# A change to a kernel

A Trainium2 kernel in raw Bass. Each change is traced through the code before it is run; then its result is given, and at the end why.

## The inputs

From the reference program:

~~~python
kernel_name = 'mk_vit_tower_postln_d4_tok_img256_r4_f0d338'
~~~

The reference program's inputs, by name, type and shape:

~~~text
x: float32 [64, 1, 224, 224]
L0_tok_weight: float32 [1600, 64]
L0_tok_bias: float32 [64]
L0_attn_Wq: float32 [64, 64]
L0_attn_bq: float32 [64]
L0_attn_Wk: float32 [64, 64]
L0_attn_bk: float32 [64]
L0_attn_Wv: float32 [64, 64]
L0_attn_bv: float32 [64]
L0_attn_Wo: float32 [64, 64]
L0_attn_bo: float32 [64]
L0_ffn_W_gat: float32 [64, 16]
L0_ffn_att_src: float32 [4, 4]
L0_ffn_att_dst: float32 [4, 4]
L0_ffn_b_gat: float32 [16]
L0_ffn_ln_gamma: float32 [16]
L0_ffn_ln_beta: float32 [16]
L0_ffn_W1: float32 [4, 64, 128]
L0_ffn_b1: float32 [4, 128]
L0_ffn_W2: float32 [4, 128, 64]
L0_ffn_b2: float32 [4, 64]
L0_ffn_edge_index: int32 [2, 262144]
L1_attn_B_re: float32 [64, 128]
L1_attn_B_im: float32 [64, 128]
L1_attn_C_re: float32 [128, 64]
L1_attn_C_im: float32 [128, 64]
L1_attn_D: float32 [64]
L1_attn_nu: float32 [128]
L1_attn_theta: float32 [128]
L1_attn_gamma_log: float32 [128]
L1_ffn_W1: float32 [64, 256]
L1_ffn_b1: float32 [256]
L1_ffn_Wg: float32 [256, 8]
L1_ffn_bg: float32 [8]
L1_ffn_Wd: float32 [8, 256, 64]
L1_ffn_bd: float32 [8, 64]
L2_attn_Wq: float32 [64, 64]
L2_attn_bq: float32 [64]
L2_attn_Wk: float32 [64, 64]
L2_attn_bk: float32 [64]
L2_attn_Wv: float32 [64, 64]
L2_attn_bv: float32 [64]
L2_ffn_route_id: int32 [64]
L2_ffn_Wi: float32 [128, 64]
L2_ffn_bi: float32 [128]
L2_ffn_Wr: float32 [2, 16, 128, 128]
L2_ffn_br: float32 [2, 16, 128]
L2_ffn_Ws: float32 [2, 1, 128, 128]
L2_ffn_bs: float32 [2, 1, 128]
L2_ffn_Wo: float32 [64, 128]
L2_ffn_bo: float32 [64]
L3_attn_wq: float32 [8, 64, 64]
L3_attn_wk: float32 [8, 64, 64]
L3_attn_wv: float32 [8, 64, 64]
L3_attn_wo: float32 [512, 64]
L3_ffn_Wg: float32 [64, 8]
L3_ffn_bg: float32 [8]
L3_ffn_W1: float32 [8, 64, 256]
L3_ffn_b1: float32 [8, 256]
L3_ffn_W2: float32 [8, 256, 64]
L3_ffn_b2: float32 [8, 64]
~~~

## The kernel

This version passes the check below. Parts that the changes do not touch are left out, as marked.

~~~python
class Chain:
    def __init__(self, engine, done):
        self.engine, self.done, self.count = engine, done, 0
    def step(self, instruction):
        self.count += 1
        instruction.then_inc(self.done, 1)
        self.engine.wait_ge(self.done, self.count)
def vit_tower(nc, A, out, stop):
    import concourse.bass as bass
    from concourse import mybir
    from contextlib import ExitStack
    F32, BF16, I32, U32 = mybir.dt.float32, mybir.dt.bfloat16, mybir.dt.int32, mybir.dt.uint32
    ALU, ACT, AX = mybir.AluOpType, mybir.ActivationFunctionType, mybir.AxisListType
    ts, ds = bass.ts, bass.ds
    P = 128
    IMAGES, S, D = 64, 51, 64
    T = IMAGES * S
    TILES = (T + P - 1) // P
    TP = TILES * P
    BANK = 512
    PATCH_COLS, STRIDE_COLS, PATCH_ROWS, NH, NW = 25, 12, 64, 3, 17
    GROUP = 8
    GCOLS = GROUP * S
    GROUPS = IMAGES // GROUP
    CHUNKS = [(c, min(BANK, TP - c)) for c in range(0, TP, BANK)]
    EDGES = A["L0_ffn_edge_index"].shape[1]
    EC = EDGES // P
    LN_EPS = 1e-5
    top = ExitStack()
    sb = lambda name, shape, dt=F32, ctx=top: ctx.enter_context(nc.sbuf_tensor(name, shape, dt))
    stage_semaphores, serial = [], [0]
    def sem(name, ctx=top):
# ... lines 33 to 35 left out
        stage_semaphores.append(nc.alloc_semaphore("%s_%d" % (name, serial[0])))
        return stage_semaphores[-1]
    psum = top.enter_context(nc.psum_tensor("psum", [P, 8 * BANK], F32))
    def bank(k, n=1):
        return psum[:, k * BANK:(k + n) * BANK]
    tok = sb("tok", [P, TILES, D])
    feat = sb("feat", [P, TP])
    ident = sb("ident", [P, P])
    ones_col = sb("ones_col", [P, 1])
    table = nc.dram_tensor("node_table", (TP, 20), F32, kind="Internal").ap()
    W, loads = {}, {}
    def weight(part, name, shape, src):
        W[name] = sb("w_" + name, shape)
        loads.setdefault(part, []).append((W[name], src))
# ... lines 50 to 57 left out
        W[name] = take(n)
        loads.setdefault(part, []).append((W[name][0:D], src))
    def bias64(part, name, n, src):
        W[name] = take(n)
        loads.setdefault(part, []).append((W[name][D:D + 1], src))
    def row(ap):
        return ap.rearrange("(a n) -> a n", a=1)
    def column(ap):
        return ap.rearrange("(n a) -> n a", a=1)
    def spread(ap, n):
        return ap.rearrange("(a n) -> a n", a=1).broadcast_to([n, ap.shape[0]])
    tw = A["L0_tok_weight"].rearrange("(r c) o -> r c o", c=PATCH_COLS)
    W["tok"] = sb("w_tok", [P, 13, D])
# ... lines 71 to 77 left out
    W["a0o"] = sb("w_a0o", [D + 1, D])
# ... lines 79 to 83 left out
    for n in ("att_src", "att_dst", "b_gat", "ln_gamma", "ln_beta"):
        weight("gat", n, [P, 16], spread(A["L0_ffn_" + n], P))
    W["f0w1"] = take(4 * P).rearrange("p (e h) -> p e h", h=P)
# ... lines 87 to 93 stand in the diff
        padded_end[0] = 0
        for n in ("B_re", "B_im"):
            weight64("attn1", n, P, A["L1_attn_" + n])
        for n in ("C_re", "C_im"):
# ... lines 98 to 101 left out
        weight64("ffn1", "f1w1", 256, A["L1_ffn_W1"])
        weight("ffn1", "f1b1", [P, 2], A["L1_ffn_b1"])
        weight("ffn1", "f1wg", [P, 2, 8], A["L1_ffn_Wg"].rearrange("(c p) e -> p c e", p=P))
        bias64("ffn1", "f1bg", 8, row(A["L1_ffn_bg"]))
# ... lines 106 to 112 stand in the diff
        for i, n in enumerate("qkv"):
            loads["attn2"] += [(W["a2"][0:D, i], A["L2_attn_W" + n]), (W["a2b"][:, i], spread(A["L2_attn_b" + n], D))]
        weight64("ffn2", "f2wi", P, A["L2_ffn_Wi"])
        weight("ffn2", "f2bi", [P, 1], column(A["L2_ffn_bi"]))
        W["f2w"] = sb("w_f2w", [P, 2, 16, P + 1])
        weight("ffn2", "f2ws", [P, 2, P], A["L2_ffn_Ws"].rearrange("l i o -> i l o"))
# ... lines 119 to 125 stand in the diff
        loads["ffn2"].append((route[0], row(A["L2_ffn_route_id"])))
        weight("attn3", "a3q", [D, 8, D], A["L3_attn_wq"].rearrange("h e d -> e h d"))
        weight("attn3", "a3k", [D, 8, D], A["L3_attn_wk"].rearrange("h e d -> e h d"))
        weight("attn3", "a3o", [D, 8, D], A["L3_attn_wo"].rearrange("(h e) d -> e h d", e=D))
        weight64("ffn3", "f3wg", 8, A["L3_ffn_Wg"])
        loads["ffn3"].append((W["f3wg"][D:D + 1], row(A["L3_ffn_bg"])))
        W["f3w1"] = take(16 * P).rearrange("p (m h) -> p m h", h=P)
        W["f3w2"] = sb("w_f3w2", [P, 16, D])
        for e in range(8):
# ... lines 135 to 141 stand in the diff
        for part in parts:
            for tile, src in loads[part]:
                engine.dma_start(tile if isinstance(tile, bass.AP) else tile[:], src).then_inc(loaded[part], 16)
    def wait_weights(engine, part):
        engine.wait_ge(loaded[part], 16 * len(loads[part]))
# ... lines 147 to 149 left out
    SC = EC // SORTS
# ... lines 151 to 154 left out
    LOW, HIGH = 64, TP // 64
    COUNTED = 256
# ... lines 157 to 163 left out
    def tokens_and_keys():
        ctx = ExitStack()
        local = lambda name, shape, dt=F32: sb(name, shape, dt, ctx)
        mark = lambda name: sem(name, ctx)
        TG = 4
        T_GROUPS, T_COLS = IMAGES // TG, TG * S
        COUNTINGS = EC // COUNTED
# ... lines 171 to 174 left out
        lo_of, hi_of = local("lo_of", [P, EC], BF16), local("hi_of", [P, EC], BF16)
        lo_mask = local("lo_mask", [P, LOW, COUNTED], BF16)
        hi_mask = local("hi_mask", [P, 2, HIGH, COUNTED], BF16)
        top8, spare = local("top8", [P, 8]), local("spare", [1, 2])
# ... lines 179 to 181 left out
        edges_in, patches_done, gelu_done, counted, most_known, lo_ready, hi_ready, masks_used = (
            mark(n) for n in ("edges_in", "patches_done", "gelu_done", "counted", "most_known", "lo_ready", "hi_ready",
                              "masks_used"))
        dve_done, consts_done, pool_done = mark("dve_done"), mark("consts_done"), mark("pool_done")
        sort_done = [mark("sort_done") for c in range(SORTS)]
        block = ctx.enter_context(nc.Block())
# ... lines 188 to 222 left out
        def _(pe):
            def count_edges(c):
                pe.wait_ge(lo_ready, c + 1)
                pe.wait_ge(hi_ready, c + 1)
                for j in range(COUNTED):
                    mm = nc.tensor.matmul(bank(4)[0:LOW, 0:HIGH], lo_mask[:, :, j], hi_mask[:, c % 2, :, j],
# ... lines 229 to 235 stand in the diff
                    pe.wait_ge(gelu_done, g - 1)
                for k in range(13):
                    K = P if k < 12 else PATCH_ROWS
                    mm = nc.tensor.matmul(bank(g % 2)[0:D, 0:T_COLS], W["tok"][0:K, k, :],
# ... lines 240 to 249 stand in the diff
            wait_weights(act, "tok")
            for g in range(T_GROUPS):
                act.wait_ge(patches_done, g + 1)
                nc.scalar.activation(feat[0:D, g * T_COLS:(g + 1) * T_COLS], bank(g % 2)[0:D, 0:T_COLS], ACT.Gelu,
                                     bias=W["tok_b"][:, 0:1]).then_inc(gelu_done, 1)
            act.wait_ge(consts_done, 4)
        @block.vector
        def _(dve):
# ... lines 258 to 267 left out
            nc.vector.tensor_reduce(count[:], fits.rearrange("p (s c) -> p s c", s=SORTS), AX.X, ALU.add).then_inc(counted, 1)
            chain.step(nc.vector.scalar_tensor_tensor(key[:], dst, 4096.0, src, ALU.mult, ALU.add))
# ... lines 270 to 292 stand in the diff
            chain.step(nc.vector.tensor_reduce(count[:, 0:1], eights[:], AX.X, ALU.add))
            chain.step(nc.vector.tensor_scalar(trips[:], count[:, 0:1], float(DEPTH - 1), None, ALU.add))
            chain.step(nc.vector.tensor_scalar(trips[:], trips[:], 2, None, ALU.arith_shift_right))
            base = 0
            for c in range(SORTS):
                part = key[:, c * SC:(c + 1) * SC]
# ... lines 299 to 311 left out
            chain.step(nc.vector.tensor_scalar(edge_src[:], field[:], float(T - 1), None, ALU.min))
            chain.step(nc.vector.tensor_scalar(field[:], as_int[:], 12, 127, ALU.arith_shift_right, ALU.bitwise_and))
# ... lines 314 to 332 stand in the diff
        parts = (slice(0, FIRST), slice(FIRST, TILES))
        FIRST_CHUNKS, BY_ACT = FIRST * P // BANK, 4
        def wide(x, part):
            return x[:, part].rearrange("p (t a) -> p t a", a=1).broadcast_to([P, part.stop - part.start, D])
# ... lines 337 to 347 stand in the diff
                nc.vector.tensor_reduce(var[:, part], squares[:, part], AX.X, ALU.add).then_inc(var_done, 1)
            for k, part in enumerate(parts):
                dve.wait_ge(std_done, k + 1)
                nc.vector.reciprocal(mean[:, part], var[:, part]).then_inc(dve_done, 1)
                dve.wait_ge(dve_done, k + 3)
                nc.vector.tensor_tensor(tok[:, part], tok[:, part], wide(mean, part), ALU.mult).then_inc(tok_done, 1)
# ... lines 354 to 358 left out
        def _(act):
            for k, part in enumerate(parts):
                act.wait_ge(centred, k + 1)
                nc.scalar.activation(squares[:, part], tok[:, part], ACT.Square).then_inc(squared, 1)
            for k, part in enumerate(parts):
                act.wait_ge(var_done, k + 1)
                nc.scalar.activation(var[:, part], var[:, part], ACT.Sqrt, bias=eps[:, 0:1], scale=1.0 / D).then_inc(std_done, 1)
            for c in range(BY_ACT):
                start, n = CHUNKS[c]
                act.wait_ge(turned, c + 1)
                nc.scalar.copy(feat[0:D, start:start + n], bank(c)[0:D, 0:n]).then_inc(copied, 1)
        @block.tensor
        def _(pe):
            for c, (start, n) in enumerate(CHUNKS):
                if c in (0, FIRST_CHUNKS):
                    pe.wait_ge(tok_done, 1 if c == 0 else 2)
                for j in range(n // P):
# ... lines 376 to 389 stand in the diff
        mark = lambda name: sem(name, ctx)
        qT, kT = local("qT", [P, T]), local("kT", [P, T])
# ... lines 392 to 396 left out
        mixT = local("mixT", [D + 1, TP])
        proj_done, proj_copied, v_done, v_copied, m_done = (mark(n) for n in ("proj_done", "proj_copied", "v_done", "v_copied", "m_done"))
        s_done, s_read, exp_in, exp_done, p_done, pT_done, pT_copied, mix_done, mix_copied, dve_done, mixT_set, z_done = (
# ... lines 400 to 403 left out
        block = ctx.enter_context(nc.Block())
        PCH = [(c, min(BANK, T - c)) for c in range(0, T, BANK)]
        @block.tensor
        def _(pe):
# ... lines 408 to 451 left out
            for g in range(GROUPS + 1):
                if g < GROUPS:
                    scores(g)
                if g >= 1:
# ... lines 456 to 462 stand in the diff
            n_proj = 0
            for c, (start, n) in enumerate(PCH):
                for dst, b in ((qT, "a0bq"), (kT, "a0bk")):
                    act.wait_ge(proj_done, n_proj + 1)
                    nc.scalar.activation(dst[0:D, start:start + n], bank(n_proj % 2)[0:D, 0:n], ACT.Identity,
                                         bias=W[b][:, 0:1]).then_inc(proj_copied, 1)
# ... lines 469 to 491 left out
        def _(sp):
            sp.wait_ge(padded_clear, 1)
            load(sp, *[part for part in loads if part not in ("tok", "attn0", "gat", "ffn0")])
# ... lines 495 to 536 left out
        first = spare_col[:]
# ... lines 538 to 541 left out
    gates = sb("gates", [P, TILES, 8])
# ... lines 543 to 559 left out
    def graph_gates():
        ctx = ExitStack()
        local = lambda name, shape, dt=F32: sb(name, shape, dt, ctx)
        mark = lambda name: sem(name, ctx)
# ... lines 564 to 574 left out
        mark1 = lambda name: sem(name, inner)
        h_done, nodes_ready, table_ready, high_ready, high_known, dve_done1 = (
            mark1(n) for n in ("h_done", "nodes_ready", "table_ready", "high_ready", "high_known", "dve_done1"))
        block = inner.enter_context(nc.Block())
        @block.tensor
        def _(pe):
            wait_weights(pe, "gat")
            for t in range(TILES):
                mm = nc.tensor.matmul(bank(0)[:, 16 * t:16 * t + 16], feat[:, t * P:(t + 1) * P], W["gat"][:],
                                      start=True, stop=True)
            for odd in range(2):
                mm = nc.tensor.matmul(bank(1)[odd * LOW:(odd + 1) * LOW, 0:TILES], ident[0:LOW, 0:LOW],
                                      last_edges[:, odd:HIGH:2], start=True, stop=True)
            mm.then_inc(h_done, 1)
# ... lines 589 to 610 left out
        def _(pool):
            nc.gpsimd.iota(lane_index[:], [[1, P]], base=0, channel_multiplier=0,
                           allow_small_or_imprecise_dtypes=True).then_inc(high_known, 1)
            pool.wait_ge(nodes_ready, 1)
            nc.gpsimd.partition_all_reduce(high_all[:], high[:], P, bass.bass_isa.ReduceOp.max).then_inc(high_known, 1)
            pool.wait_ge(high_known, 2)
        @block.sync
        def _(sp):
            sp.wait_ge(nodes_ready, 1)
            sp.dma_start(table.rearrange("(t p) f -> p t f", p=P), nodes[:]).then_inc(table_ready, 16)
            sp.wait_ge(table_ready, 16)
            sp.dma_start(last_row[:], spread(table[T - 1], P)).then_inc(last_in, 16)
# ... lines 623 to 642 left out
        HALF = TILES // 2
        PICK_BANK = (2, 6)
        block = inner.enter_context(nc.Block())
# ... lines 646 to 735 left out
                    def step(ins, k):
                        ins.then_inc(dve_done2, 1)
                        dve.wait_ge(dve_done2, i * (DEPTH * STEPS) + (q * STEPS + k))
# ... lines 739 to 773 left out
        mean, var, eps = local3("mean", [P, TILES]), local3("var", [P, TILES]), local3("eps", [P, 1])
# ... lines 775 to 777 left out
        block = inner.enter_context(nc.Block())
# ... lines 779 to 825 left out
        def _(act):
            act.wait_ge(own_wanted, 1)
            nc.scalar.activation(own[:, 0:2], own[:, 0:2], ACT.Exp).then_inc(own_given, 1)
            act.wait_ge(std_wanted, 1)
            nc.scalar.activation(var[:], var[:], ACT.Sqrt, bias=eps[:, 0:1], scale=1.0 / 16).then_inc(std_given, 1)
            act.wait_ge(pair_wanted, 1)
            nc.scalar.activation(shared["gap"][:], shared["gap"][:], ACT.Exp).then_inc(pair_given, 1)
        inner.close()
        ctx.close()
    def experts(name, part, E, HC, w1, b1, w2, b2, z):
        ctx = ExitStack()
# ... lines 837 to 844 stand in the diff
        def _(pe):
            wait_weights(pe, part)
            done_tiles = 0
            def up(c):
                start, n = CHUNKS[c]
                for m in range(M):
                    k = c * M + m
                    if k >= 4:
                        pe.wait_ge(gelu_done, k - 3)
                    nc.tensor.matmul(bank(k % 4)[:, 0:n], w1[:, m, :], feat[:, start:start + n],
                                     start=True, stop=True).then_inc(h_done, 1)
            def down(c):
                start, n = CHUNKS[c]
                pe.wait_ge(gelu_done, (c + 1) * M)
                for j in range(n // P):
                    t = start // P + j
# ... lines 861 to 877 stand in the diff
            for c, (start, n) in enumerate(CHUNKS):
                if c >= 2:
                    act.wait_ge(y_done, CHUNKS[c - 1][0] // P)
                for m in range(M):
                    k = c * M + m
                    act.wait_ge(h_done, k + 1)
                    nc.scalar.activation(hidden[:, c % 2, m, 0:n], bank(k % 4)[:, 0:n], ACT.Gelu,
                                         bias=b1[:, m:m + 1]).then_inc(gelu_done, 1)
        @block.vector
        def _(dve):
            chain = Chain(dve, dve_done)
            for t in range(TILES):
                dve.wait_ge(y_done, t + 1)
                g = gates[:, t, 0:E].rearrange("p (e a) -> p e a", a=1).broadcast_to([P, E, D])
                nc.vector.tensor_tensor(weighed[:, t % 2], bank(4 + t % 2)[:, 0:E * D].rearrange("p (e f) -> p e f", f=D),
                                        g, ALU.mult).then_inc(y_read, 1)
                dve.wait_ge(y_read, t + 1)
# ... lines 895 to 900 stand in the diff
        ctx = ExitStack()
        z = sb("z0", [P, TILES, D], F32, ctx)
        experts("e0_", "ffn0", 4, 1, W["f0w1"], W["f0b1"], W["f0w2"], W["f0b2"], z)
        norm("n0f_", z[:].rearrange("p t f -> p (t f)"))
        ctx.close()
    def recurrent1():
        ctx = ExitStack()
        local = lambda name, shape, dt=F32: sb(name, shape, dt, ctx)
        mark = lambda name: sem(name, ctx)
# ... lines 910 to 919 left out
        c_minus = local("c_minus", [P, D])
        keep = local("keep", [P, D])
# ... lines 922 to 924 left out
        x_re, x_im = local("x_re", [P, TP]), local("x_im", [P, TP])
        (bu_done, bu_read, dve_done, pool_done, exps, sines, angles_ready, x_set, z_done, x_done) = (mark(n) for n in (
            "bu_done", "bu_read", "dve_done", "pool_done", "exps", "sines", "angles_ready", "x_set", "z_done", "x_done"))
        z = psum[:, 4 * BANK:4 * BANK + TILES * D]
        block = ctx.enter_context(nc.Block())
        @block.gpsimd
        def _(pool):
            nc.gpsimd.iota(step_no[:], [[1, S]], base=0, channel_multiplier=0,
                           allow_small_or_imprecise_dtypes=True).then_inc(pool_done, 1)
            nc.gpsimd.memset(x_re[:, T:TP], 0.0).then_inc(x_set, 1)
            nc.gpsimd.memset(x_im[:, T:TP], 0.0).then_inc(x_set, 1)
# ... lines 936 to 941 stand in the diff
                for k, w in enumerate(("B_re", "B_im")):
# ... lines 943 to 956 stand in the diff
            nc.scalar.activation(decay[:], W["nu"][:], ACT.Exp).then_inc(exps, 1)
            nc.scalar.activation(gamma[:], W["gamma_log"][:], ACT.Exp).then_inc(exps, 1)
            act.wait_ge(exps, 2)
            nc.scalar.activation(decay[:], decay[:], ACT.Exp, scale=-1.0).then_inc(exps, 1)
            act.wait_ge(angles_ready, 1)
            nc.scalar.activation(wave[:], angle[:], ACT.Sin).then_inc(sines, 1)
# ... lines 963 to 978 left out
            chain.step(nc.vector.tensor_scalar(keep[0:D], ident[0:D, 0:D], W["D"][:, 0:1], None, ALU.mult))
# ... lines 980 to 1012 left out
    def single_expert1():
        ctx = ExitStack()
        local = lambda name, shape, dt=F32: sb(name, shape, dt, ctx)
        mark = lambda name: sem(name, ctx)
        E = 8
        z = local("z1", [P, TILES, D])
        inner = ExitStack()
        local1 = lambda name, shape, dt=F32: sb(name, shape, dt, inner)
        mark1 = lambda name: sem(name, inner)
        hidden = local1("hidden1", [P, 2, TP])
# ... lines 1023 to 1030 stand in the diff
            wait_weights(pe, "ffn1")
            k = 0
            for start, n in CHUNKS:
                for c in range(2):
                    if k >= 4:
                        pe.wait_ge(gelu_done, k - 3)
                    nc.tensor.matmul(bank(k % 4)[:, 0:n], W["f1w1"][:, c * P:(c + 1) * P], feat[:, start:start + n],
                                     start=True, stop=True).then_inc(h_done, 1)
                    k += 1
            pe.wait_ge(gelu_done, k)
            for t in range(TILES):
                cols = slice(t * P, (t + 1) * P)
# ... lines 1043 to 1046 left out
            mm.then_inc(g_done, 1)
            for t in range(TILES):
                cols = slice(t * P, (t + 1) * P)
                if t >= 2:
# ... lines 1051 to 1059 stand in the diff
            k = 0
            for start, n in CHUNKS:
                for c in range(2):
                    act.wait_ge(h_done, k + 1)
                    nc.scalar.activation(hidden[:, c, start:start + n], bank(k % 4)[:, 0:n], ACT.Gelu,
                                         bias=W["f1b1"][:, c:c + 1]).then_inc(gelu_done, 1)
                    k += 1
            act.wait_ge(exp_wanted, 1)
            nc.scalar.activation(score[:], score[:], ACT.Exp).then_inc(exp_given, 1)
        @block.vector
        def _(dve):
            chain = Chain(dve, dve_done)
            dve.wait_ge(g_done, 1)
            logits = bank(6)[:, 0:TILES * E].rearrange("p (t e) -> p t e", e=E)
            chain.step(nc.vector.tensor_reduce(high[:], logits, AX.X, ALU.max))
            nc.vector.tensor_tensor(score[:], logits, per(high[:], E), ALU.subtract).then_inc(exp_wanted, 1)
            dve.wait_ge(exp_given, 1)
            chain.step(nc.vector.tensor_reduce(total[:], score[:], AX.X, ALU.add))
# ... lines 1078 to 1084 stand in the diff
                nc.vector.tensor_tensor(weighed[:, t % 2], bank(4 + t % 2).rearrange("p (e f) -> p e f", f=D), g,
                                        ALU.mult).then_inc(y_read, 1)
                dve.wait_ge(y_read, t + 1)
# ... lines 1088 to 1093 stand in the diff
        ctx.close()
    def regrouped2():
        ctx = ExitStack()
        local = lambda name, shape, dt=F32: sb(name, shape, dt, ctx)
        mark = lambda name: sem(name, ctx)
        H, HD, R = 8, 8, IMAGES
        ROWS = S * H
# ... lines 1101 to 1112 left out
        mixT = local("mixT2", [P, TP])
# ... lines 1114 to 1123 left out
        block = ctx.enter_context(nc.Block())
        @block.gpsimd
        def _(pool):
            nc.gpsimd.memset(qkv_all[R:P, 0:2], 0.0).then_inc(pad_set, 1)
            nc.gpsimd.memset(mixT[D:P, :], 0.0).then_inc(pad_set, 1)
            pool.wait_ge(pad_set, 2)
            nc.gpsimd.memset(mixT[0:D, T:TP], 0.0).then_inc(pad_set, 1)
        @block.tensor
        def _(pe):
# ... lines 1133 to 1179 left out
            for g in range(GROUPS):
                if g >= 2:
                    pe.wait_ge(t_copied, g - 1)
                for j in range(GROUP):
                    mm = nc.tensor.transpose(bank(4 + g % 2)[0:D, j * S:(j + 1) * S], mixed[:, :, g * GROUP + j],
# ... lines 1185 to 1191 stand in the diff
            nc.scalar.activation(qkv[:, 0], qkv[:, 0], ACT.Exp).then_inc(q_given, 1)
            act.wait_ge(k_wanted, 1)
# ... lines 1194 to 1204 left out
        def _(dve):
# ... lines 1206 to 1233 left out
            nc.vector.tensor_reduce(q_sum[:], q3, AX.X, ALU.add).then_inc(qs_ready, 1)
            dve.wait_ge(qs_done, 1)
            chain.step(nc.vector.reciprocal(q_scale[:], bank(1)[0:S, 0:H]))
            for h in range(H):
                dve.wait_ge(o_done, h + 1)
# ... lines 1239 to 1250 stand in the diff
        (in_done, in_read, dve_done, ready, staged, one_done, one_read, two_done, two_read, pad_set, z_done,
         passed, dve_passed) = (mark(n) for n in (
             "in_done", "in_read", "dve_done", "ready", "staged", "one_done", "one_read", "two_done", "two_read", "pad_set",
# ... lines 1254 to 1263 stand in the diff
            wait_weights(dve, "ffn2")
            for l in range(2):
                shared_w = W["f2ws"][:, l].rearrange("p (a o) -> p a o", a=1).broadcast_to([P, 16, P])
# ... lines 1267 to 1271 left out
            with dve.Fori(0, IMAGES // TURN) as i:
                for q in range(TURN):
# ... lines 1274 to 1276 left out
                    for l in range(2):
                        ins = nc.vector.tensor_copy(mine[q][l][:], ww[:, l, ds(e, 1), :].rearrange("p a o -> p (a o)"))
                    ins.then_inc(staged, 1)
        @block.tensor
        def _(pe):
            wait_weights(pe, "ffn2")
            for c, (start, n) in enumerate(CHUNKS):
                if c >= 2:
                    pe.wait_ge(in_read, c - 1)
                nc.tensor.matmul(bank(c % 2)[:, 0:n], W["f2wi"][:], feat[:, start:start + n],
                                 start=True, stop=True).then_inc(in_done, 1)
            pe.wait_ge(in_read, len(CHUNKS))
            with pe.Fori(0, IMAGES // TURN) as i:
# ... lines 1290 to 1303 stand in the diff
            for c, (start, n) in enumerate(CHUNKS):
                act.wait_ge(in_done, c + 1)
                nc.scalar.activation(h0[:, start:start + n], bank(c % 2)[:, 0:n], ACT.Relu,
                                     bias=W["f2bi"][:, 0:1]).then_inc(in_read, 1)
# ... lines 1308 to 1322 stand in the diff
        mark = lambda name: sem(name, ctx)
        H, HALF = 8, 64
# ... lines 1325 to 1331 left out
        mixT = local("mixT3", [P, TP])
# ... lines 1333 to 1340 left out
        block = ctx.enter_context(nc.Block())
        @block.gpsimd
        def _(pool):
            for q in range(2):
                nc.gpsimd.memset(x[q][:], 0.0).then_inc(ready, 1)
                nc.gpsimd.memset(prob[q][:], 0.0).then_inc(ready, 1)
            pool.wait_ge(ready, 4)
            for half in (keys[0], keys[1], wkq, wvo, mixT):
                nc.gpsimd.memset(half[D:P], 0.0).then_inc(ready, 1)
            pool.wait_ge(ready, 9)
            nc.gpsimd.memset(mixT[0:D, T:TP], 0.0).then_inc(ready, 1)
        @block.tensor
        def _(pe):
# ... lines 1354 to 1407 left out
                for q in (1, 0):
                    pair(q, i * 2 + (3 - q))
# ... lines 1410 to 1416 stand in the diff
            nc.scalar.copy(wkq[0:D].rearrange("d h e -> d (h e)"), bank(0)[0:D, :]).then_inc(w_copied, 1)
            nc.scalar.copy(wvo[0:D].rearrange("d s h e -> d (s h e)"), bank(1)[0:D, :]).then_inc(w_copied, 1)
# ... lines 1419 to 1442 left out
        def _(dve):
# ... lines 1444 to 1454 left out
                def step(ins, k):
                    ins.then_inc(dve_done, 1)
                    dve.wait_ge(dve_done, steps_before + k)
# ... lines 1458 to 1478 left out
            for n in range(1 + 2 * LOOPS, PAIRS):
# ... lines 1480 to 1486 stand in the diff
        inner = ExitStack()
        mark1 = lambda name: sem(name, inner)
        score = sb("score3", [P, TILES, 8], F32, inner)
        g_done, exp_wanted, exp_given, dve_done = (mark1(n) for n in ("g_done3", "exp_wanted3", "exp_given3", "dve_done3"))
        shared = {}
        block = inner.enter_context(nc.Block())
        @block.tensor
        def _(pe):
            wait_weights(pe, "ffn3")
            for t in range(TILES):
                g = bank(6)[:, t * 8:(t + 1) * 8]
                mm = nc.tensor.matmul(g, feat[:, t * P:(t + 1) * P], W["f3wg"], start=True, stop=True)
            mm.then_inc(g_done, 1)
        @block.vector
        def _(dve):
            chain = Chain(dve, dve_done)
            dve.wait_ge(g_done, 1)
            chain.step(nc.vector.tensor_copy(score[:], bank(6)[:, 0:TILES * 8].rearrange("p (t e) -> p t e", e=8)))
            gap, finish = top_two(chain, "g3", inner, score[:], 8, exp_wanted, exp_given)
            shared["gap"] = gap
            chain.step(finish())
        @block.scalar
        def _(act):
            act.wait_ge(exp_wanted, 1)
            nc.scalar.activation(shared["gap"][:], shared["gap"][:], ACT.Exp).then_inc(exp_given, 1)
# ... lines 1512 to 1522 left out
    ctx = ExitStack()
    written = sem("written")
    block = ctx.enter_context(nc.Block())
    @block.sync
    def _(sp):
        rows_out = out.rearrange("b s d -> (b s) d")
        whole = T // P
        sp.dma_start(rows_out[0:whole * P].rearrange("(t p) d -> p t d", p=P), tok[:, 0:whole, :]).then_inc(written, 16)
        sp.dma_start(rows_out[whole * P:T], tok[0:T - whole * P, whole, :]).then_inc(written, 16)
        for part in loads:
            wait_weights(sp, part)
        sp.wait_ge(written, 32)
# ... lines 1535 to 1538 left out
    A = {k: np.asarray(v) for k, v in inputs.items() if k not in ("L3_attn_wv",)}
    for n in ("L0_attn_Wq", "L0_attn_Wk", "L0_attn_Wv", "L0_attn_Wo", "L2_attn_Wq", "L2_attn_Wk", "L2_attn_Wv",
              "L2_ffn_Wi", "L2_ffn_Wo", "L0_ffn_b1"):
        A[n] = A[n].T
    for n in ("L0_ffn_att_src", "L0_ffn_att_dst"):
        A[n] = A[n].reshape(16)
# ... lines 1545 to 1567 left out
~~~

## The check

Each version is built for the chip and then run in the instruction-level simulator with its race detector on. The run must end, and the outputs must be finite and agree with the reference within bounds. A version can fail by a data race, a semaphore race, a deadlock, NaN or inf, wrong values, a read of memory that it has not written, or a refusal by the build. The simulator fills memory that was never written with NaN and refuses most reads of bytes that still belong to an earlier tile. The race detector takes semaphore waits and drains, with what follows from them, as order. Queue order serves between TensorE's matmuls and transposes, except in the row-tile case below; on another engine it does not order a compute instruction's write after an earlier compute instruction's read, whatever the distance. It also counts as data races, when nothing orders them, two engines on one PSUM bank and 32-partition quadrant, reads included; two matmuls from different row tiles of one tiling mode into one bank and quadrant; and two Pool instructions in which different Q7 cores both read or both write the same 16 partitions, the cores being counted from each operand's start partition. A wait on an engine's compute instruction covers its earlier compute instructions. Most reads of SBUF or PSUM bytes last written under another tensor's name are refused, padding included.

## Change 1, to the kernel above

~~~diff
--- before.py
+++ after.py
@@ -87,7 +87,7 @@
     loads["ffn0"] = [(W["f0w1"][0:D], A["L0_ffn_W1"].rearrange("e d h -> d e h"))]
     weight("ffn0", "f0b1", [P, 4], A["L0_ffn_b1"])
     weight("ffn0", "f0w2", [P, 4, D], A["L0_ffn_W2"].rearrange("e h d -> h e d"))
-    bias64("ffn0", "f0b2", 4 * D, A["L0_ffn_b2"].rearrange("(a e) d -> a (e d)", a=1))
+    weight("ffn0", "f0b2", [P, 4 * D], spread(A["L0_ffn_b2"].rearrange("e d -> (e d)"), P))
     route = []
     def later_weights():
         padded["layers 1-3"] = sb("padded1", [P, 4224])
@@ -106,7 +106,7 @@
         W["f1wd"] = sb("w_f1wd", [P, 2, 8, D])
         for c in range(2):
             loads["ffn1"].append((W["f1wd"][:, c], A["L1_ffn_Wd"][:, c * P:(c + 1) * P, :].rearrange("e p d -> p e d")))
-        bias64("ffn1", "f1bd", 8 * D, A["L1_ffn_bd"].rearrange("(a e) d -> a (e d)", a=1))
+        weight("ffn1", "f1bd", [P, 8 * D], spread(A["L1_ffn_bd"].rearrange("e d -> (e d)"), P))
         W["a2"] = take(3 * D).rearrange("p (i d) -> p i d", i=3)
         W["a2b"] = sb("w_a2b", [D, 3, D])
         loads["attn2"] = []
@@ -119,7 +119,7 @@
         weight("ffn2", "f2bs", [P, 2], A["L2_ffn_bs"])
         weight("ffn2", "f2br", [P, 2, 16], A["L2_ffn_br"])
         weight("ffn2", "f2wo", [P, D], A["L2_ffn_Wo"])
-        bias64("ffn2", "f2bo", D, row(A["L2_ffn_bo"]))
+        weight("ffn2", "f2bo", [P, D], spread(A["L2_ffn_bo"], P))
         for layer in range(2):
             loads["ffn2"].append((W["f2w"][:, layer, :, 0:P], A["L2_ffn_Wr"][layer].rearrange("e i o -> i e o")))
         route.append(sb("route", [1, IMAGES], I32))
@@ -135,7 +135,7 @@
             loads["ffn3"] += [(W["f3w1"][0:D, 2 * e:2 * e + 2], A["L3_ffn_W1"][e].rearrange("d (c h) -> d c h", c=2)),
                               (W["f3w2"][:, 2 * e:2 * e + 2], A["L3_ffn_W2"][e].rearrange("(c h) d -> h c d", c=2))]
         weight("ffn3", "f3b1", [P, 16], A["L3_ffn_b1"])
-        bias64("ffn3", "f3b2", 8 * D, A["L3_ffn_b2"].rearrange("(a e) d -> a (e d)", a=1))
+        weight("ffn3", "f3b2", [P, 8 * D], spread(A["L3_ffn_b2"].rearrange("e d -> (e d)"), P))
     loaded = {part: sem("loaded_" + part) for part in (
         "tok", "attn0", "gat", "ffn0", "attn1", "ffn1", "attn2", "ffn2", "attn3", "ffn3")}
     def load(engine, *parts):
@@ -229,7 +229,6 @@
                                           start=(c == 0 and j == 0), stop=(c == COUNTINGS - 1 and j == COUNTED - 1))
                 mm.then_inc(masks_used, 1)
             wait_weights(pe, "tok")
-            counted_now = 0
             for g in range(T_GROUPS):
                 pe.wait_ge(rows_in[g % 2], 16 * 2 * NH * (g // 2 + 1))
                 if g >= 2:
@@ -240,10 +239,7 @@
                                           rows[0:K, g % 2, :, 2 * k:2 * k + STRIDE_COLS * (NW - 1) + 1:STRIDE_COLS],
                                           start=(k == 0), stop=(k == 12))
                 mm.then_inc(patches_done, 1)
-                if g % 3 == 0 and g > 0:
-                    count_edges(counted_now)
-                    counted_now += 1
-            for c in range(counted_now, COUNTINGS):
+            for c in range(COUNTINGS):
                 count_edges(c)
         @block.scalar
         def _(act):
@@ -270,23 +266,6 @@
             chain.step(nc.vector.scalar_tensor_tensor(key[:], key[:], 1.0, fits, ALU.add, ALU.mult))
             chain.step(nc.vector.tensor_scalar(key[:], key[:], -1.0, None, ALU.add))
             chain.step(nc.vector.memset(order[:], -1.0))
-            def mask_high(c):
-                cols = hi_of[:, c * COUNTED:(c + 1) * COUNTED]
-                for lane in range(HIGH - 1):
-                    ins = nc.vector.tensor_scalar(hi_mask[:, c % 2, lane], cols, float(lane), None, ALU.is_equal)
-                ins.then_inc(hi_ready, 1)
-            for q in range(2):
-                nc.vector.memset(hi_mask[:, q, HIGH - 1], 0.0)
-            mask_high(0)
-            for c in range(COUNTINGS):
-                if c >= 1:
-                    dve.wait_ge(masks_used, c)
-                cols = lo_of[:, c * COUNTED:(c + 1) * COUNTED]
-                for lane in range(LOW):
-                    ins = nc.vector.tensor_scalar(lo_mask[:, lane], cols, float(lane), None, ALU.is_equal)
-                ins.then_inc(lo_ready, 1)
-                if c + 1 < COUNTINGS:
-                    mask_high(c + 1)
             dve.wait_ge(most_known, 1)
             chain.step(nc.vector.tensor_scalar(eights[:], most[:], 7.0, 8.0, ALU.add, ALU.max))
             chain.step(nc.vector.tensor_scalar(eights[:], eights[:], 3, None, ALU.arith_shift_right))
@@ -314,19 +293,36 @@
             chain.step(nc.vector.tensor_copy(edge_dlo[:], field[:]))
             chain.step(nc.vector.tensor_scalar(field[:], as_int[:], 19, None, ALU.arith_shift_right))
             chain.step(nc.vector.tensor_copy(edge_dhi[:], field[:]))
+            def mask_high(c):
+                cols = hi_of[:, c * COUNTED:(c + 1) * COUNTED]
+                for lane in range(HIGH - 1):
+                    ins = nc.vector.tensor_scalar(hi_mask[:, c % 2, lane], cols, float(lane), None, ALU.is_equal)
+                ins.then_inc(hi_ready, 1)
+            for q in range(2):
+                nc.vector.memset(hi_mask[:, q, HIGH - 1], 0.0)
+            mask_high(0)
+            for c in range(COUNTINGS):
+                if c >= 1:
+                    dve.wait_ge(masks_used, c)
+                cols = lo_of[:, c * COUNTED:(c + 1) * COUNTED]
+                for lane in range(LOW):
+                    ins = nc.vector.tensor_scalar(lo_mask[:, lane], cols, float(lane), None, ALU.is_equal)
+                ins.then_inc(lo_ready, 1)
+                if c + 1 < COUNTINGS:
+                    mask_high(c + 1)
             dve.wait_ge(masks_used, COUNTINGS)
             chain.step(nc.vector.tensor_copy(last_edges[:], bank(4)[0:LOW, 0:HIGH]))
         ctx.close()
         later_weights()
-    def norm(name, z):
+    def norm(name, z, residual=False):
         ctx = ExitStack()
         mark = lambda n: sem(name + n, ctx)
         mean = sb(name + "mean", [P, TILES], F32, ctx)
         var = sb(name + "var", [P, TILES], F32, ctx)
         eps = sb(name + "eps", [P, 1], F32, ctx)
         squares = sb(name + "squares", [P, TILES, D], F32, ctx)
-        dve_done, centred, squared, var_done, std_done, tok_done, turned, copied = (
-            mark(n) for n in ("dve_done", "centred", "squared", "var_done", "std_done", "tok_done", "turned", "copied"))
+        dve_done, added, centred, squared, var_done, std_done, tok_done, turned, copied = (
+            mark(n) for n in ("dve_done", "added", "centred", "squared", "var_done", "std_done", "tok_done", "turned", "copied"))
         z3 = z.rearrange("p (t f) -> p t f", f=D)
         block = ctx.enter_context(nc.Block())
         FIRST = 12
@@ -337,11 +333,17 @@
         @block.vector
         def _(dve):
             nc.vector.memset(eps[:], LN_EPS)
-            for part in parts:
-                nc.vector.tensor_reduce(mean[:, part], z3[:, part], AX.X, ALU.add).then_inc(dve_done, 1)
+            whole = tok if residual else z3
+            if residual:
+                for part in parts:
+                    nc.vector.tensor_tensor(tok[:, part], z3[:, part], tok[:, part], ALU.add).then_inc(added, 1)
+            for k, part in enumerate(parts):
+                if residual:
+                    dve.wait_ge(added, k + 1)
+                nc.vector.tensor_reduce(mean[:, part], whole[:, part], AX.X, ALU.add).then_inc(dve_done, 1)
             for k, part in enumerate(parts):
                 dve.wait_ge(dve_done, k + 1)
-                nc.vector.scalar_tensor_tensor(tok[:, part], wide(mean, part), -1.0 / D, z3[:, part],
+                nc.vector.scalar_tensor_tensor(tok[:, part], wide(mean, part), -1.0 / D, whole[:, part],
                                                ALU.mult, ALU.add).then_inc(centred, 1)
             for k, part in enumerate(parts):
                 dve.wait_ge(squared, k + 1)
@@ -376,14 +378,19 @@
                     mm = nc.tensor.transpose(bank(c)[0:D, j * P:(j + 1) * P], tok[:, start // P + j, :], ident[:])
                 mm.then_inc(turned, 1)
         ctx.close()
-    def close_block(pe, z, branch, bias=None, done=None):
+    def close_block(pe, z, *products):
         for t in range(TILES):
-            pairs = list(branch(t)) + [(feat[:, t * P:(t + 1) * P], ident[:, 0:D])]
-            if bias is not None:
-                pairs.append((feat[:, t * P:(t + 1) * P], bias))
-            for i, (l, r) in enumerate(pairs):
-                mm = nc.tensor.matmul(z[:, t * D:(t + 1) * D], l, r, start=(i == 0), stop=(i == len(pairs) - 1))
+            for i, (x, w) in enumerate(products):
+                mm = nc.tensor.matmul(z[:, t * D:(t + 1) * D], x[:, t * P:(t + 1) * P], w,
+                                      start=(i == 0), stop=(i == len(products) - 1))
         return mm
+    def add_biases(pool, done, spare, n, biases):
+        chain = Chain(pool, done)
+        for e in range(n):
+            gate = gates[:, :, e:e + 1].broadcast_to([P, TILES, D])
+            bias = biases[:, e * D:(e + 1) * D].rearrange("p (a f) -> p a f", a=1).broadcast_to([P, TILES, D])
+            chain.step(nc.gpsimd.tensor_tensor(spare[:], gate, bias, ALU.mult))
+            chain.step(nc.gpsimd.tensor_tensor(tok[:], tok[:], spare[:], ALU.add))
     def attention0():
         ctx = ExitStack()
         local = lambda name, shape, dt=F32: sb(name, shape, dt, ctx)
@@ -456,7 +463,7 @@
                     mix(g - 1)
             pe.wait_ge(mix_copied, GROUPS)
             pe.wait_ge(mixT_set, 6)
-            close_block(pe, z, lambda t: [(mixT[:, t * P:(t + 1) * P], W["a0o"][:])]).then_inc(z_done, 1)
+            close_block(pe, z, (mixT, W["a0o"][:]), (feat, ident[:, 0:D])).then_inc(z_done, 1)
         @block.scalar
         def _(act):
             wait_weights(act, "attn0")
@@ -837,8 +844,9 @@
         mark = lambda n: sem(name + n, ctx)
         hidden = sb(name + "hidden", [P, 2, E * HC, BANK], F32, ctx)
         weighed = sb(name + "weighed", [P, 2, E, D], F32, ctx)
-        h_done, gelu_done, y_done, y_read, z_part, dve_done = (
-            mark(n) for n in ("h_done", "gelu_done", "y_done", "y_read", "z_part", "dve_done"))
+        spare = sb(name + "spare", [P, TILES, D], F32, ctx)
+        h_done, gelu_done, y_done, y_read, z_part, dve_done, biases_added = (
+            mark(n) for n in ("h_done", "gelu_done", "y_done", "y_read", "z_part", "dve_done", "biases_added"))
         block = ctx.enter_context(nc.Block())
         M = E * HC
         @block.tensor
@@ -861,17 +869,20 @@
                     if t >= 2:
                         pe.wait_ge(y_read, t - 1)
                     y = bank(4 + t % 2)
-                    nc.tensor.matmul(y[:, 0:E * D], feat[:, t * P:(t + 1) * P], b2, start=True, stop=False)
                     for e in range(E):
                         for h in range(HC):
                             mm = nc.tensor.matmul(y[:, e * D:(e + 1) * D], hidden[:, c % 2, e * HC + h, j * P:(j + 1) * P],
-                                                  w2[:, e * HC + h, :], start=False, stop=(e == E - 1 and h == HC - 1))
+                                                  w2[:, e * HC + h, :], start=(h == 0), stop=(h == HC - 1))
                     mm.then_inc(y_done, 1)
             up(0)
             for c in range(1, len(CHUNKS)):
                 up(c)
                 down(c - 1)
             down(len(CHUNKS) - 1)
+        @block.gpsimd
+        def _(pool):
+            wait_weights(pool, part)
+            add_biases(pool, biases_added, spare, E, b2)
         @block.scalar
         def _(act):
             wait_weights(act, part)
@@ -895,6 +906,7 @@
                 nc.vector.tensor_reduce(z[:, t], weighed[:, t % 2].rearrange("p e f -> p f e"), AX.X,
                                         ALU.add).then_inc(z_part, 1)
             dve.wait_ge(z_part, TILES)
+            dve.wait_ge(biases_added, 2 * E)
             chain.step(nc.vector.tensor_tensor(z[:], z[:], tok[:], ALU.add))
         ctx.close()
     def experts0():
@@ -936,6 +948,17 @@
         @block.tensor
         def _(pe):
             wait_weights(pe, "attn1")
+            ends = [n * GCOLS // P for n in range(GROUPS)] + [TILES]
+            def close(groups):
+                pe.wait_ge(x_done, groups)
+                if groups == GROUPS:
+                    pe.wait_ge(x_set, 2)
+                for t in range(ends[groups - 1], ends[groups]):
+                    cols, y = slice(t * P, (t + 1) * P), z[:, t * D:(t + 1) * D]
+                    nc.tensor.matmul(y, x_re[:, cols], W["C_re"][:], start=True, stop=False)
+                    nc.tensor.matmul(y, x_im[:, cols], c_minus[:], start=False, stop=False)
+                    mm = nc.tensor.matmul(y, feat[:, cols], keep[:], start=False, stop=True)
+                mm.then_inc(z_done, 1)
             for g in range(GROUPS):
                 if g >= 2:
                     pe.wait_ge(bu_read, g - 1)
@@ -943,14 +966,10 @@
                     mm = nc.tensor.matmul(bank(2 * (g % 2) + k)[:, 0:GCOLS], W[w][:], feat[:, g * GCOLS:(g + 1) * GCOLS],
                                           start=True, stop=True)
                 mm.then_inc(bu_done, 1)
-            pe.wait_ge(x_done, GROUPS)
-            pe.wait_ge(x_set, 2)
-            for t in range(TILES):
-                cols = slice(t * P, (t + 1) * P)
-                nc.tensor.matmul(z[:, t * D:(t + 1) * D], x_re[:, cols], W["C_re"][:], start=True, stop=False)
-                nc.tensor.matmul(z[:, t * D:(t + 1) * D], x_im[:, cols], c_minus[:], start=False, stop=False)
-                mm = nc.tensor.matmul(z[:, t * D:(t + 1) * D], feat[:, cols], keep[:], start=False, stop=True)
-            mm.then_inc(z_done, 1)
+                if g >= 2:
+                    close(g - 1)
+            close(GROUPS - 1)
+            close(GROUPS)
         @block.scalar
         def _(act):
             wait_weights(act, "attn1")
@@ -1023,8 +1042,10 @@
         score = local1("score1", [P, TILES, E])
         high, total = local1("high1", [P, TILES]), local1("total1", [P, TILES])
         weighed = local1("weighed1", [P, 2, E, D])
-        (h_done, gelu_done, g_done, exp_wanted, exp_given, y_done, y_read, z_part, dve_done) = (mark1(n) for n in (
-            "h_done", "gelu_done", "g_done", "exp_wanted", "exp_given", "y_done", "y_read", "z_part", "dve_done"))
+        spare = local1("spare1", [P, TILES, D])
+        (h_done, gelu_done, g_done, exp_wanted, exp_given, y_done, y_read, z_part, dve_done, gates_ready, biases_added) = (mark1(n) for n in (
+            "h_done", "gelu_done", "g_done", "exp_wanted", "exp_given", "y_done", "y_read", "z_part", "dve_done",
+            "gates_ready", "biases_added"))
         block = inner.enter_context(nc.Block())
         @block.tensor
         def _(pe):
@@ -1051,9 +1072,14 @@
                     pe.wait_ge(y_read, t - 1)
                 y = bank(4 + t % 2)
                 for c in range(2):
-                    nc.tensor.matmul(y, hidden[:, c, cols], W["f1wd"][:, c].rearrange("p e d -> p (e d)"),
-                                     start=(c == 0), stop=False)
-                nc.tensor.matmul(y, feat[:, cols], W["f1bd"], start=False, stop=True).then_inc(y_done, 1)
+                    mm = nc.tensor.matmul(y, hidden[:, c, cols], W["f1wd"][:, c].rearrange("p e d -> p (e d)"),
+                                          start=(c == 0), stop=(c == 1))
+                mm.then_inc(y_done, 1)
+        @block.gpsimd
+        def _(pool):
+            wait_weights(pool, "ffn1")
+            pool.wait_ge(gates_ready, 1)
+            add_biases(pool, biases_added, spare, E, W["f1bd"])
         @block.scalar
         def _(act):
             wait_weights(act, "ffn1")
@@ -1078,7 +1104,8 @@
             chain.step(nc.vector.reciprocal(total[:], total[:]))
             chain.step(nc.vector.tensor_tensor(score[:], score[:], per(total[:], E), ALU.mult))
             first_largest(chain, gates[:], score[:], high[:], lane_index, E)
-            chain.step(nc.vector.tensor_tensor(gates[:], gates[:], score[:], ALU.mult))
+            nc.vector.tensor_tensor(gates[:], gates[:], score[:], ALU.mult).then_inc(gates_ready, 1)
+            dve.wait_ge(gates_ready, 1)
             for t in range(TILES):
                 dve.wait_ge(y_done, t + 1)
                 g = gates[:, t].rearrange("p (e a) -> p e a", a=1).broadcast_to([P, E, D])
@@ -1088,6 +1115,7 @@
                 nc.vector.tensor_reduce(z[:, t], weighed[:, t % 2].rearrange("p e f -> p f e"), AX.X,
                                         ALU.add).then_inc(z_part, 1)
             dve.wait_ge(z_part, TILES)
+            dve.wait_ge(biases_added, 2 * E)
             chain.step(nc.vector.tensor_tensor(z[:], z[:], tok[:], ALU.add))
         inner.close()
         norm("n1f_", z[:].rearrange("p t f -> p (t f)"))
@@ -1185,7 +1213,7 @@
                                              ident[0:S, 0:S])
                 mm.then_inc(t_done, 1)
             pe.wait_ge(t_copied, GROUPS)
-            close_block(pe, z, lambda t: [(mixT[:, t * P:(t + 1) * P], ident[:, 0:D])]).then_inc(z_done, 1)
+            close_block(pe, z, (mixT, ident[:, 0:D])).then_inc(z_done, 1)
         @block.scalar
         def _(act):
             act.wait_ge(q_wanted, 1)
@@ -1239,12 +1267,12 @@
                 nc.vector.tensor_scalar(mixed[:, h * HD:(h + 1) * HD, :].rearrange("p d r -> p (d r)"), bank(2 + h % 2)[0:S, :],
                                         q_scale[:, h:h + 1], None, ALU.mult).then_inc(o_read, 1)
         ctx.close()
-        norm("n2a_", z)
+        norm("n2a_", z, residual=True)
     def routed2():
         ctx = ExitStack()
         local = lambda name, shape, dt=F32: sb(name, shape, dt, ctx)
         mark = lambda name: sem(name, ctx)
-        TURN = 4
+        TURN = 8
         h0, h2 = local("h0", [P, TP]), local("h2", [P, TP])
         h1 = [local("h1_%d" % q, [P, S]) for q in range(TURN)]
         mine = [[local("mine%d%d" % (q, l), [P, P + 1]) for l in range(2)] for q in range(TURN)]
@@ -1254,10 +1282,14 @@
              "z_done", "passed", "dve_passed"))
         z = psum[:, 0:TILES * D]
         ww = W["f2w"]
+        place = lambda first, q: bank(first + q // 2)[:, q % 2 * 256:q % 2 * 256 + S]
         block = ctx.enter_context(nc.Block())
         @block.gpsimd
         def _(pool):
             nc.gpsimd.memset(h2[:, T:TP], 0.0).then_inc(pad_set, 1)
+            wait_weights(pool, "ffn2")
+            nc.gpsimd.tensor_tensor(tok[:], tok[:], W["f2bo"][:].rearrange("p (a f) -> p a f", a=1).broadcast_to([P, TILES, D]),
+                                    ALU.add).then_inc(pad_set, 1)
         @block.vector
         def _(dve):
             chain = Chain(dve, dve_done)
@@ -1290,14 +1322,14 @@
                 for q in range(TURN):
                     pe.wait_ge(staged, i * TURN + (q + 1))
                     pe.sem_inc(passed, 1)
-                    nc.tensor.matmul(bank(q)[:, 0:S], mine[q][0][:, 0:P], h0[:, ds(i * (TURN * S) + q * S, S)],
+                    nc.tensor.matmul(place(0, q), mine[q][0][:, 0:P], h0[:, ds(i * (TURN * S) + q * S, S)],
                                      start=True, stop=True).then_inc(one_done, 1)
                 for q in range(TURN):
                     pe.wait_ge(one_read, i * TURN + (q + 1))
-                    nc.tensor.matmul(bank(4 + q)[:, 0:S], mine[q][1][:, 0:P], h1[q][:], start=True, stop=True).then_inc(two_done, 1)
+                    nc.tensor.matmul(place(4, q), mine[q][1][:, 0:P], h1[q][:], start=True, stop=True).then_inc(two_done, 1)
             pe.wait_ge(two_read, IMAGES + TURN)
             pe.wait_ge(pad_set, 1)
-            close_block(pe, z, lambda t: [(h2[:, t * P:(t + 1) * P], W["f2wo"][:])], W["f2bo"][:]).then_inc(z_done, 1)
+            close_block(pe, z, (h2, W["f2wo"][:])).then_inc(z_done, 1)
         @block.scalar
         def _(act):
             wait_weights(act, "ffn2")
@@ -1308,15 +1340,15 @@
             with act.Fori(0, IMAGES // TURN) as i:
                 for q in range(TURN):
                     act.wait_ge(one_done, i * TURN + (q + 1))
-                    nc.scalar.activation(h1[q][:], bank(q)[:, 0:S], ACT.Relu,
+                    nc.scalar.activation(h1[q][:], place(0, q), ACT.Relu,
                                          bias=mine[q][0][:, P:P + 1]).then_inc(one_read, 1)
                 for q in range(TURN):
                     act.wait_ge(two_done, i * TURN + (q + 1))
                     act.sem_inc(dve_passed, 1)
-                    nc.scalar.activation(h2[:, ds(i * (TURN * S) + q * S, S)], bank(4 + q)[:, 0:S], ACT.Relu,
+                    nc.scalar.activation(h2[:, ds(i * (TURN * S) + q * S, S)], place(4, q), ACT.Relu,
                                          bias=mine[q][1][:, P:P + 1]).then_inc(two_read, 1)
         ctx.close()
-        norm("n2f_", z)
+        norm("n2f_", z, residual=True)
     def heads3():
         ctx = ExitStack()
         local = lambda name, shape, dt=F32: sb(name, shape, dt, ctx)
@@ -1410,7 +1442,7 @@
             for n in range(1 + 2 * LOOPS, PAIRS):
                 pair(n % 2, n + 1, n < PAIRS - 1)
             pe.wait_ge(o_read, PAIRS + 2)
-            close_block(pe, z, lambda t: [(mixT[:, t * P:(t + 1) * P], ident[:, 0:D])]).then_inc(z_done, 1)
+            close_block(pe, z, (mixT, ident[:, 0:D])).then_inc(z_done, 1)
         @block.scalar
         def _(act):
             act.wait_ge(w_done, 1)
@@ -1480,7 +1512,7 @@
                 pair(n % 2, n + 1, n * STEPS, n * 2 * S, stages=n + 2 < PAIRS)
             copy_mix((PAIRS - 1) % 2, PAIRS, (PAIRS - 1) * 2 * S)
         ctx.close()
-        norm("n3a_", z)
+        norm("n3a_", z, residual=True)
     def experts3():
         ctx = ExitStack()
         z = sb("z3", [P, TILES, D], F32, ctx)
~~~

### Trace

1. The diff, hunk by hunk.
- `f0b2`, `f1bd`, `f2bo`, `f3b2`: become own tensors spread over 128 partitions (256, 512, 64, 512 floats).
- Token stage: `count_edges` and the DVE masks move later (bank 4, `lo_mask`, `hi_mask`).
- `norm`: optional residual through `tok`, semaphore `added`.
- `close_block`: takes (x, w) products; the feat identity goes except in attention0.
- `add_biases`: new Pool helper on `tok`, `spare`, `gates`.
- `experts` and `single_expert1`: bias matmul gone, Pool adds biases, `biases_added`, `gates_ready`.
- `recurrent1`: z closed per group, `z_done` incremented per group.
- `routed2`: TURN 4 to 8, PSUM slots through `place`, Pool adds `f2bo` to `tok`.
- `n2a_`, `n2f_`, `n3a_`: residual norms.

2. Are the new bias tensors legal and written before use? `spread` gives shape [P, n] from a flattened array, `weight` loads all 128 partitions, and Pool runs `wait_weights` first in each block. The source of `f0b2` has 4*64 = 256 values, matching `[P, 4 * D]`. These sizes are 1 to 2 KiB per partition. The bytes are written under their own names.

3. Do the token-stage waits form a cycle? PE finishes all 16 patch groups, then for c=0 waits `lo_ready` 1 and `hi_ready` 1. DVE now reaches the masks after the sorting, which needs `most_known`; the printed count path reduces on DVE and does not need `masks_used`. For c=0 DVE signals `hi_ready` 1, `lo_ready` 1, `hi_ready` 2, then waits `masks_used` 1, which PE gives after c=0. For c=1 the same alternation holds, and the last trip skips `mask_high`. The final `masks_used, COUNTINGS` is met. `hi_mask` half c%2 is rewritten by `mask_high(c+1)` after `masks_used` c, so the product c-1 that used it is finished. Who writes `lo_of` is left out; the old masks read it earlier, so it was written before. No cycle is shown.

4. Is the residual norm ordered? Part 0 is added into `tok` with `added` 1, part 1 with 2; each reduce waits k+1. The centring reads `whole` after `dve_done` k+1, which follows that reduce. One input lies in PSUM and one in SBUF, so the one-PSUM-input limit of VectorE is kept. `tok` holds the same values that the feat identity product carried. This closes.

5. Can Pool's bias add race in `experts`? Pool alone writes `tok` and `spare`, each step waits on its count through `Chain`, and DVE reads `tok` only after `biases_added, 2 * E` (8 for E=4, 16 for E=8). Gates are only read. All Pool operands are SBUF. PE reads `feat`, not `tok`. In `single_expert1` Pool waits `gates_ready` 1, signalled by the multiplication that finishes `gates`. The PSUM groups now use `start=(h == 0)`: for e=0 h=0 starts and h=1 ends before e=1 clears bank bits. The Trainium skill's PSUM page says that start clears bits, not data, so finished columns stay. These additions hold.

6. Does `recurrent1` read x too early? 408 columns per group give `ends` = 0, 3, 6, 9, 12, 15, 19, 22, 26. At g=2 `close(1)` waits `x_done` 1 and reads tiles 0 to 2, columns 0 to 383, below 408. `close(7)` covers tiles 19 to 21, up to column 2815, below 2856. `close(8)` covers 22 to 25 and waits `x_set` 2 for the padding. z occupies banks 4 to 7 and the bu products banks 0 to 3. `keep` comes before the group work in the DVE stream. How `x_done` is incremented is left out; the former wait for GROUPS fits one per group.

7. Does the Pool addition in `routed2` upset `pad_set`? PE's wait for 1 needs the h2 padding memset, which is Pool's first increment, and the tok add comes second on the same engine after a wait. The norm reads `tok` after the block. Closed.

8. What are the PSUM slots with TURN 8? `bank(first + q // 2)[:, q % 2 * 256:q % 2 * 256 + S]`. With first=0, q=0 uses bank 0 columns 0 to 50, and q=1 uses bank 0 columns 256 to 306; q=6 and q=7 share bank 3. With first=4 the pairs share banks 4 to 7. The bytes are disjoint, but every output covers all 128 partitions, hence all four quadrants.

9. Is PE's write for q=1 ordered against ACT's read for q=0? At i=0, PE waits `staged` 1, issues the q=0 matmul with `one_done` 1, waits `staged` 2, and writes `place(0, 1)` in bank 0. ACT waits `one_done` 1 and reads `place(0, 0)` in bank 0. PE does not wait on `one_read` until its second q loop. `staged` comes from DVE's copies; could a left-out DVE wait (lines 1274 to 1276) bring in `one_read` for this turn? A wait for this turn's q=0 read before staging q=1 is not shown, and ACT's own next waits are only on `one_done` 2. ACT's read waits for 1, not 2, so it also does not follow the q=1 write. The two accesses stand unordered in either direction.

10. Middle trip, i=4, q=2 and 3: ACT waits `one_done` 35 and reads bank 1; PE needs only `staged` 36 before writing bank 1. Last trip, i=7, q=7: PE writes bank 3 after `staged` 64 while ACT may read q=6 after `one_done` 63. The second stage is similar: the q=1 matmul into bank 4 waits `one_read` 2, which ACT reaches before its `two_done` loop; ACT's read of q=0 needs only `two_done` 1. That pair is unordered in every trip. Here the printed lines suffice: between `one_read` 2 and the bank 4 write there is no wait on `two_read`.

11. The Trainium skill's PSUM page states that TensorE writing and ScalarE reading one bank and quadrant collide even at disjoint columns. In the previous layout `bank(q)` and `bank(4 + q)` kept each slot in its own bank.

12. Weighing: the bias, residual, counting and recurrence changes close on their waits. The pairing of two slots in one bank in `routed2` leaves PE and ACT unordered on bank 0 and on bank 4 on the first trip already. No deadlock or value fault is shown before it. The forecast is a data race by PSUM bank conflict.

Verdict before the run: it fails with a data race (chance of passing: 4 in 100).

### Result

The version failed with a data race.

~~~text
PsumBankConflict: PSUM bank conflict (core 0): PE WRITE(psum) and the earlier Activation READ(psum) both use PSUM bank 0, partitions 0-31, and nothing orders them: the earlier instruction is Activation instruction #205 and engine PE is only synchronized with Activation instructions through #204.
Prior Instruction I-8083 : ACT Activation wait:S[one_done_168]>=R[Activation_tmp_8080] out=[dt.float32@h1_0_set:[[51, 128], [1, 51]]] in=[dt.float32@psum_set:[[4096, 128], [1, 51]], dt.float32@mine00_set+128:[[129, 128], [1, 1]], 1, 0] func=ActivationFunctionType.Relu  update:S[one_read_169]++1
Current Instruction I-7943 :  PE Matmult out=[dt.float32@psum_set+256:[[4096, 128], [1, 51]]] in=[dt.float32@h0_set:R[PE_tmp_7941][[3328, 128], [1, 51]], dt.float32@mine10_set:[[129, 128], [1, 128]]] start_tensor_calc=True stop_tensor_calc=True tile_size=(128, 128) tile_position=(0, 0)  update:S[one_done_168]++1
~~~

## Trying a fix

Step 9 found it. PE I-7943 writes `psum_set+256` with `mine10` (q=1) while ACT I-8083, #205, reads bank 0 with `mine00` (q=0); PE is synchronized only through #204. Step 10's bank 4 pairs are the same slip. Each q needs its own bank, reused after its own reads.

~~~diff
--- before.py
+++ after.py
@@ -1283,5 +1283,5 @@
         z = psum[:, 0:TILES * D]
         ww = W["f2w"]
-        place = lambda first, q: bank(first + q // 2)[:, q % 2 * 256:q % 2 * 256 + S]
+        place = lambda first, q: bank(q)[:, first * 64:first * 64 + S]
         block = ctx.enter_context(nc.Block())
         @block.gpsimd
~~~

Each q gets bank q: stage one at column 0, stage two at column 256. Stage two's write follows this slot's `one_read`. The new risk is the next trip's stage one write, which needs the previous `two_read`; `staged` should carry it, since DVE overwrites the bias column which that ACT read used. This rests partly on left-out waits. TURN stays 8. Layer 3, not yet reached, could still hide a fault. Chance of passing: 86 in 100.

The patched version passed the check.

The pass confirms that giving each q its own bank, with both stages of a slot inside it, removes the conflict in the simulator; the patched version was not run on a chip. It cures the fault without a new wait and keeps TURN 8. "Each q needs its own bank" is too strong: a wait between the two accesses would also order them. That `staged` covers bank reuse across trips leaned partly on left-out waits. Other hunks were not tested alone.

## Why change 1 failed

The rule that decides is that two engines on one PSUM bank and quadrant must be ordered even where their bytes are disjoint; the check and the skill's PSUM page both give it. In the passing kernel TURN was 4 and `bank(q)`, `bank(4 + q)` gave each image of a turn its own bank in each stage.

The PSUM page measures TensorE writes against ScalarE reads at disjoint columns as a collision with error 1004 and says that colliding readers mostly get wrong data, so a run on a chip could fail the same way; it was not run there.

The trace in hindsight. The forecast was right, and steps 9 and 10 decided it. Step 3 is false in "`hi_mask` half c%2 is rewritten by `mask_high(c+1)`": that call writes half (c+1)%2, which product c-1 used. Step 2 is false in "1 to 2 KiB per partition", since `f2bo` holds 64 floats, 256 bytes. Step 2 is also false in saying that Pool runs `wait_weights` first in each block: in `routed2` the h2 memset comes before it, though the wait still precedes the use of `f2bo`. Step 5 is too general in "h=1 ends": `experts0` passes HC = 1, so there each expert's group is the single matmul with h=0, and the conclusion is the same. The bank 4 pair in step 10 is not named by the message; in the patched version stage two of each q has a bank that no other q uses. Steps 3 and 6 rested on left-out lines for `lo_of` and `x_done`, and step 9 had to allow for left-out DVE waits; the message settles that none ordered this pair. The pass settles the others for the simulator only.

To carry over. When a change packs several slots that two engines use into one PSUM bank and 32-partition quadrant, check that each engine's access to one slot is ordered against the other engine's access to its neighbour; disjoint columns do not separate them.
